# A change to a kernel

A Trainium2 kernel in raw Bass. Each change is traced through the code before it is run; then its result is given, and at the end why.

## The inputs

The reference program's inputs, by name, type and shape:

~~~text
x: float32 [8, 64, 512]
ctx_1024: float32 [8, 1601, 256]
L0_xattn_Wq: float32 [512, 2048]
L0_xattn_Wk: float32 [256, 2048]
L0_xattn_Wv: float32 [256, 2048]
L0_xattn_Wo: float32 [2048, 512]
L0_xattn_gq: float32 [128]
L0_xattn_gk: float32 [128]
L0_attn_w_attn: float32 [512, 1536]
L0_attn_b_attn: float32 [1536]
L0_attn_w_proj: float32 [512, 512]
L0_attn_b_proj: float32 [512]
L0_ffn_w_gate_up: float32 [4096, 512]
L0_ffn_w_proj: float32 [512, 2048]
~~~

## The kernel

This version passes the check below. Parts that the changes do not touch are left out, as marked.

~~~python
import itertools
from contextlib import ExitStack
import concourse.bass as bass
import numpy as np
from concourse import mybir
F32 = mybir.dt.float32
F32R = mybir.dt.float32r
BF16 = mybir.dt.bfloat16
ALU = mybir.AluOpType
ACT = mybir.ActivationFunctionType
AX_X = mybir.AxisListType.X
P = 128
BANK = 512
# ... lines 14 to 16 left out
        self.nc, self.at, self.end = nc, start, end
    def take(self, name, shape, dt=F32):
        size = int(np.prod(shape[1:])) * mybir.dt.size(dt)
        size = -(-size // 32) * 32
        assert self.at + size <= self.end, (name, self.at, size, self.end)
        t = self.nc.alloc_sbuf_tensor_at(name, shape, dt, offset=self.at)
        self.at += size
        return t
def products(pe, dst, l_hi, l_lo, r_hi, r_lo, first, last):
    pe.matmul(dst, l_hi, r_hi, start=first, stop=False)
    pe.matmul(dst, l_hi, r_lo, start=False, stop=False)
    return pe.matmul(dst, l_lo, r_hi, start=False, stop=last)
def low_part(dve, lo, src, hi):
    return dve.tensor_tensor(lo, src, hi.bitcast(F32), ALU.subtract)
def perceiver_block(nc, x, ctx, ctxT, wq, wk, wkT, wv, wo, gq, gk, w_attn, b_qk, b_v, w_proj, b_proj,
                    wguT, wpT, out):
    B, TQ, DM = x.shape
    TK, CD = ctx.shape[1], ctx.shape[2]
    HD = gq.shape[0]
    H = wq.shape[1] // HD
    NT = B * TQ
    MT = NT // P
    KD = DM // P
    KC = CD // P
    HQ = H * TQ
    GH = BANK // HD
    NG = H // GH
    TT = -(-TK // P)
    SH = 16
    SD = DM // SH
    FF = wpT.shape[0]
    FT = FF // P
    NJ = FF // BANK
    NQK = 2 * DM // P
# ... lines 51 to 54 left out
    with ExitStack() as whole:
# ... lines 56 to 58 left out
        def bank(i, n=1):
            return ps[:, i * BANK:(i + n) * BANK]
# ... lines 61 to 67 left out
        ident = lasting.take("ident", [P, P])
        neg_half = lasting.take("neg_half", [P, 16])
        resid = lasting.take("resid", [P, MT, DM])
        gain = lasting.take("gain", [P, 1])
        gk_col = lasting.take("gk_col", [P, 1])
# ... lines 73 to 92 left out
        work = Region(nc, keys_end, top)
# ... lines 94 to 113 left out
        N = len(tiles)
        PART = 8
        LAST = (B - 1) * TT
# ... lines 117 to 133 left out
        work = Region(nc, keys_end, top)
# ... lines 135 to 178 left out
        pc_hi0 = value_work.take("pc_hi0", [P, KC, B, TQ], F32R)
# ... lines 180 to 182 left out
        assert value_work.at == w_at
# ... lines 184 to 187 left out
        pc_lo = value_work.take("pc_lo", [P, NH3, KC, B, TQ], F32R)
        attn_end = keys_end + 102 * KIB
        assert value_work.at <= attn_end
        attn_weights = Region(nc, attn_end, top)
        wa_hi = attn_weights.take("wa_hi", [P, 2, KD, BANK], F32R)
        wa_lo = attn_weights.take("wa_lo", [P, 2, KD, BANK], F32R)
# ... lines 194 to 206 stand in the diff
        bias_qk = work.take("bias_qk", [P, NQK])
        mask = work.take("mask", [P, TQ])
        mask_b = work.take("mask_b", [P, TQ])
        row_max = work.take("row_max", [P, 2, SH])
        row_scale = work.take("row_scale", [P, 2, SH])
        p_diag = work.take("p_diag", [P, 2, SH, P])
        pT = work.take("pT", [P, 4, BANK])
        wa_raw3 = work.take("wa_raw3", [P, KD, BANK])
        over = Region(nc, lasting_end, keys_end)
        w_bf = over.take("w_bf", [P, 3 * NJ, 4, BANK], BF16)
        wa_raw2 = over.take("wa_raw2", [P, KD, BANK])
        over_pc_raw0 = pc_raw0[:].rearrange("p b k n -> p (b k n)").rearrange("p (k n) -> p k n", k=2 * KD)
        wa_raw = (over_pc_raw0[:, 0:KD], over_pc_raw0[:, KD:2 * KD], wa_raw2[:], wa_raw3[:])
# ... lines 220 to 226 stand in the diff
        hT_hi = work.take("hT_hi", [P, 2, BANK], F32R)
        hT_lo = work.take("hT_lo", [P, 2, BANK], F32R)
        h_sq = work.take("h_sq", [P, 2, BANK])
        sq_sum = work.take("sq_sum", [P, BANK])
# ... lines 231 to 257 left out
        consts = sem("consts")
# ... lines 259 to 301 left out
        w_bf_in = sem("w_bf_in")
        wa_hi_done, wa_lo_done = sem("wa_hi_done"), sem("wa_lo_done")
        mask_done = sem("mask_done")
        x1_done = sem("x1_done")
        qk_mm, qk_biased = sem("qk_mm"), sem("qk_biased")
        v_mm, v_biased = sem("v_mm"), sem("v_biased")
        causal_mm, causal_scaled, causal_max, causal_shift, causal_exped = (
            sem("causal_mm"), sem("causal_scaled"), sem("causal_max"), sem("causal_shift"), sem("causal_exped"))
        causal_sum, causal_rec, diag_top, diag_low = (
            sem("causal_sum"), sem("causal_rec"), sem("diag_top"), sem("diag_low"))
        pT_turned, pT_copied, attend_mm = sem("pT_turned"), sem("pT_copied"), sem("attend_mm")
        aT_hi_done, aT_lo_done, biased = sem("aT_hi_done"), sem("aT_lo_done"), sem("biased")
        proj_mm, x2_done = sem("proj_mm"), sem("x2_done")
        wide_dve, wide_act, wide_pool = sem("wide_dve"), sem("wide_act"), sem("wide_pool")
# ... lines 316 to 339 left out
        def context_before(u):
            if u in EARLY_CN.values():
                return None
            return max(v for v in range(u) if v not in EARLY_CN.values() and v % 3 == u % 3) if u >= 3 else None
# ... lines 344 to 355 left out
        for f in range(FT):
            j, fc = f // 4, f % 4
            if fc == 0:
# ... lines 359 to 364 stand in the diff
            pe.wait_ge(wide_act, i + 1)
            pe.wait_ge(wide_pool, 3 * min(i + 1, 2) + 2 * late)
            if late:
                pe.wait_ge(wide_dve, late)
        GATE_BANKS, UP_BANKS = (0, 6), (1, 7)
        Q_BANKS, T_BANKS, F_BANKS = (7, 0, 1), (2, 3), (4, 5, 6)
        NQT = NG * MT
        WK_STEPS = (1, 3, 5, 7, 8, 10, 11, 13)
# ... lines 373 to 379 stand in the diff
        PW = BANK // P
        HPB = SH // 4
        width = GH * TQ
        def pe_program(pe):
            for m in range(MT):
                if m == 0:
                    pe.wait_ge(consts, 3)
# ... lines 387 to 389 left out
                for k in range(KD):
                    t = pe.transpose(bank(m % 2)[:, k * P:(k + 1) * P], q_n[:, m % 2, k * P:(k + 1) * P], ident[:])
# ... lines 392 to 405 left out
            def key_bank(s, g):
                kb, cols, i = g % 2, slice(g * BANK, (g + 1) * BANK), s % 4
# ... lines 408 to 412 left out
                for k in range(KC):
                    done = products(pe, bank(kb), cT_hi[:, i, k], cT_lo[:, i, k],
# ... lines 415 to 417 left out
            for n in range(NQT + 3):
                g, m = divmod(n, MT)
                if n < NQT:
                    cols = slice(m * P, (m + 1) * P)
# ... lines 422 to 427 left out
                    for k in range(KD):
                        if m == 0:
                            pe.wait_ge(wq_lo_done, KD * g + k + 1)
                        done = products(pe, bank(Q_BANKS[n % 3]), xT_hi[:, k, cols], xT_lo[:, k, cols],
# ... lines 432 to 451 left out
            def scores(s, half):
# ... lines 453 to 461 left out
                for k in range(KC):
                    done = products(pe, bank(S_BANK + half), cT_hi[:, i, k], cT_lo[:, i, k],
# ... lines 464 to 466 left out
            def denominators(v):
# ... lines 468 to 474 left out
                for half in range(2):
# ... lines 476 to 480 left out
                    done = pe.matmul(dst, ones[0:n], lo[:, hh], start=False, stop=v == N - 1)
# ... lines 482 to 484 left out
            def weighted_context(v, c2):
# ... lines 486 to 501 left out
                for half in range(2):
                    hh = slice(half * BANK, (half + 1) * BANK)
                    done = products(pe, bank(first + c2 * 2 + half), c_hi[:, cc], c_lo[:, cc], hi[:, hh], lo[:, hh], t == 0 or v == LAST + PART,
                                    t == TT - 1 or v == LAST + PART - 1)
                if c2 == 1 and v == LAST + PART:
                    done = denominators(v)
                done.then_inc(av_mm, 1)
            def last_context():
# ... lines 510 to 515 left out
                for half in range(2):
                    hh = slice(half * BANK, (half + 1) * BANK)
                    for c2 in range(KC):
                        cc = slice(c2 * P, (c2 + 1) * P)
                        done = products(pe, bank(PART_AV_BANK + c2 * 2 + half), c_hi[:, cc], c_lo[:, cc], hi[:, hh],
# ... lines 521 to 547 left out
            def value(head, b0, b1):
# ... lines 549 to 557 left out
                for k in range(KC):
                    sums_hi, sums_lo = (pc[:, b0:b1].rearrange("p b q -> p (b q)") for pc in (pc_hi[i][:, k], pc_lo[:, i, k]))
                    done = products(pe, bank(bk)[:, b0 * TQ:b1 * TQ], wv_hi[:, i, k], wv_lo[:, i, k], sums_hi, sums_lo,
# ... lines 561 to 563 left out
            def value_output(m, heads):
                cols = slice(m * P, (m + 1) * P)
                pe.wait_ge(oT_lo_done, heads[-1] + 1)
                pe.wait_ge(wo_lo_done, heads[-1] + 1)
                if heads[0] == 0 and O_BANK + m == PART_SUM_BANK + 1:
                    pe.wait_ge(sum_refined, 2 * (B - 1) + 3)
                for hd in heads:
                    done = products(pe, bank(O_BANK + m), oT_hi[:, hd % NH3, cols], oT_lo[:, hd % NH3, cols],
                                    wo_hi[:, hd % NH4], wo_lo[:, hd % NH4], hd == 0, hd == H - 1)
                if heads[-1] == H - 1:
                    done.then_inc(o_done, 1)
                elif len(heads) == 1 and m == MT - 1:
                    done.then_inc(wo_mm, 1)
            value(0, 0, B - 1)
            value(0, B - 1, B)
            value(1, 0, B)
            for head in range(H - NH3):
                for m in range(MT):
# ... lines 582 to 589 stand in the diff
                    pe.wait_ge(ln_lo, MT + m - 1)
                for k in range(KD):
                    t = pe.transpose(bank(2 + m % 2)[:, k * P:(k + 1) * P], normed[:, m % 2, k * P:(k + 1) * P],
                                     ident[:])
                t.then_inc(ln_turned, 1)
            def qk_chunk(m0, j):
                n, jj, i = j // PW, j % PW, QK_CHUNKS.index((m0, j))
                ws, toks = slice(jj * P, (jj + 1) * P), slice(m0 * P, (m0 + 2) * P)
                if j == 0:
                    pe.wait_ge(ln_lo, MT + m0 + 2)
                    pe.wait_ge(wa_lo_done, 2 * KD)
                if i < 2:
# ... lines 602 to 608 stand in the diff
                for k in range(KD):
# ... lines 610 to 628 stand in the diff
                    pe.wait_ge(ln_lo, MT + MT)
                else:
                    pe.wait_ge(causal_scaled, 4 * m)
                for j in range(HPB):
                    for r in range(4):
                        rows = slice(r * SD, (r + 1) * SD)
                        for half in range(2):
                            tk = slice(m * P + half * TQ, m * P + (half + 1) * TQ)
# ... lines 637 to 684 stand in the diff
                    pe.wait_ge(causal_scaled, 4 * MT)
                if m >= 2:
                    pe.wait_ge(ln_lo, 2 * MT + m - 1)
                for k in range(KD):
                    t = pe.transpose(bank(2 + m % 2)[:, k * P:(k + 1) * P], normed[:, m % 2, k * P:(k + 1) * P],
# ... lines 690 to 721 stand in the diff
                if f % 4 == 0:
# ... lines 723 to 729 stand in the diff
                if f == 0 and m0 == 2:
                    pe.wait_ge(ln_lo, 2 * MT + MT)
                if f == 1:
                    if up:
                        pe.wait_ge(x2_done, MT)
                    else:
                        pe.wait_ge(aT_lo_done, MT)
                if f >= 2:
                    if up:
                        pe.wait_ge(h_done, f - 1)
                    else:
                        pe.wait_ge(silu_done, f - 1)
                for k in range(KD):
                    pe.matmul(bank(bk)[:, toks], wt[:, blk, k, ws], zT_hi[:, k, toks], start=k == 0, stop=False)
                    done = pe.matmul(bank(bk)[:, toks], wt[:, blk, k, ws], zT_lo[:, k, toks],
                                     start=False, stop=k == KD - 1)
                if m1 == MT:
                    done.then_inc(up_mm if up else gate_mm, 1)
            def down(f):
# ... lines 749 to 751 left out
                for m in range(MT):
                    cols = slice(m * P, (m + 1) * P)
                    dst, w = bank(2 + m), wt[:, 3 * (f // 4) + 2, f % 4]
                    if f == 0:
                        if m < 2:
                            pe.wait_ge(ln_lo, 2 * MT + MT)
                        else:
                            pe.wait_ge(pT_copied, 4 * MT)
                    pe.matmul(dst, hT_hi[:, f % 2, cols], w, start=f == 0, stop=False)
                    done = pe.matmul(dst, hT_lo[:, f % 2, cols], w, start=False, stop=f == FT - 1)
                    if m == MT - 1 or f == FT - 1:
                        done.then_inc(down_mm, 1)
# ... lines 764 to 771 stand in the diff
                gate_or_up(f, 1, 2 if f < 2 else 0, MT)
                if f > 0:
                    down(f - 1)
# ... lines 775 to 777 left out
            for m in range(MT):
                cols = slice(m * P, (m + 1) * P)
                pe.matmul(bank(7)[:, m:m + 1], sq_sum[:, cols], ones_col[:], start=True, stop=False)
                done = pe.matmul(bank(7)[:, m:m + 1], h_sq[:, (FT - 1) % 2, cols], ones_col[:], start=False, stop=True)
            done.then_inc(ssq_mm, 1)
            down(FT - 1)
        def dve_program(dve):
            def stats(m, first, r):
                i = r * MT + m
                dve.wait_ge(*first)
                dve.bn_stats(stat[:, m, 0:6], resid[:, m, :]).then_inc(ln_stat, 1)
# ... lines 789 to 796 left out
            def low_turned(m, bk, hi, lo, r):
                cols = slice(m * P, (m + 1) * P)
                dve.wait_ge(ln_hi, r * MT + m + 1)
                low_part(dve, lo[:, :, cols], bank(bk).rearrange("p (k t) -> p k t", k=KD),
                         hi[:, :, cols]).then_inc(ln_lo, 1)
# ... lines 802 to 809 left out
            def low_wk(i):
                k, cols = i // NG, slice(i % NG * BANK, (i % NG + 1) * BANK)
# ... lines 812 to 840 left out
            for n in range(NQT + 3):
                g, m = divmod(n, MT)
                if n >= 3:
# ... lines 844 to 846 left out
                    cols = slice(mi * P, (mi + 1) * P)
# ... lines 848 to 1149 left out
            def low_wa(n, k):
                i = [(0, 0), (1, 0), (0, 1), (1, 1), (0, 2), (1, 2), (0, 3), (1, 3)].index((n, k)) \
                    if n < 2 else n * KD + k
                dve.wait_ge(wa_hi_done, i + 1)
                low_part(dve, wa_lo[:, n % 2, k], wa_raw[n][:, k], wa_hi[:, n % 2, k]).then_inc(wa_lo_done, 1)
# ... lines 1155 to 1164 left out
            for head in range(H):
                dve.wait_ge(oT_hi_done, head + 1)
                low_part(dve, oT_lo[:, head % NH3], bank(value_bank(head)), oT_hi[:, head % NH3]).then_inc(oT_lo_done, 1)
# ... lines 1168 to 1171 left out
                if head + 2 < H:
                    low_head_weights(head + 2)
                    low_pc(head + 2)
                if head == 1:
# ... lines 1176 to 1186 stand in the diff
                    dve.wait_ge(ln_turned, MT + m - 1)
                norm(m, normed[:, m % 2, :], 1)
            def value_bias(m):
                dve.wait_ge(v_mm, m + 1)
                if m == 0:
                    dve.wait_ge(bias_in[1], 16)
                dve.tensor_tensor(v_nat[:, m], bank(6 + m % 2), bias_v[:], ALU.add).then_inc(v_biased, 1)
            def causal_shifted(m):
                i = m % 2
                dve.wait_ge(causal_mm, m + 1)
                if m == 0:
                    dve.wait_ge(mask_done, 1)
                if m >= 2:
                    dve.wait_ge(diag_top, m - 1)
                    dve.wait_ge(diag_low, m - 1)
                for r in range(4):
                    dve.scalar_tensor_tensor(
                        out=sc[:, i].rearrange("p (j r) k -> p r j k", r=4)[:, r],
                        in0=bank(r)[:, 0:HPB * TQ].rearrange("p (j k) -> p j k", j=HPB),
                        scalar=float(SD) ** -0.5,
                        in1=mask[:].unsqueeze(1).broadcast_to([P, HPB, TQ]),
                        op0=ALU.mult, op1=ALU.add).then_inc(causal_scaled, 1)
# ... lines 1209 to 1221 stand in the diff
                    dve.wait_ge(consts, 12)
                if m >= 2:
# ... lines 1224 to 1287 stand in the diff
                dve.wait_ge(up_mm, f + 1)
                if f >= 2:
                    dve.wait_ge(h_squared, f - 1)
                dve.tensor_tensor(hT[:, i], silu[:, i], bank(UP_BANKS[i]), ALU.mult).then_inc(h_done, 1)
# ... lines 1292 to 1299 stand in the diff
            dve.tensor_scalar(h_rstd[:], bank(7)[:, 0:MT], 1.0 / FF, FFN_EPS, ALU.mult, ALU.add).then_inc(h_var, 1)
            dve.wait_ge(h_rstd_done, 1)
            for m in range(MT):
                dve.wait_ge(down_mm, FT - 1 + m + 1)
                dve.scalar_tensor_tensor(out=y_out[:, m], in0=bank(2 + m), scalar=h_rstd[:, m:m + 1],
                                         in1=resid[:, m, :], op0=ALU.mult, op1=ALU.add).then_inc(y_done, 1)
        def act_program(act):
            act.preload_act_table_set("natural_log_exp_and_others")
            def high_turned(m, bk, hi, r):
                act.wait_ge(ln_turned, r * MT + m + 1)
                act.copy(hi[:, :, m * P:(m + 1) * P], bank(bk).rearrange("p (k t) -> p k t", k=KD)).then_inc(ln_hi, 1)
            def high_wq(g, k):
# ... lines 1312 to 1315 left out
                act.copy(wq_hi[:, g % 2, k], wq_raw[:, g % 2, k]).then_inc(wq_hi_done, 1)
# ... lines 1317 to 1323 left out
            def high_wk(i):
                k, cols = i // NG, slice(i % NG * BANK, (i % NG + 1) * BANK)
# ... lines 1326 to 1402 left out
            def key_square(s, g):
# ... lines 1404 to 1412 left out
                for h in range(GH):
                    head = bank(g % 2)[0:n, h * HD:(h + 1) * HD]
                    done = act.activation(head, head, ACT.Square, accum_out=k_sum[0:n, i, g * GH + h:g * GH + h + 1])
# ... lines 1416 to 1586 left out
            for head in range(H):
# ... lines 1588 to 1590 left out
                act.copy(oT_hi[:, head % NH3], bank(value_bank(head))).then_inc(oT_hi_done, 1)
                if head + 2 < H:
# ... lines 1593 to 1595 left out
                if head >= 3 * GH:
                    for n in range(2):
                        high_wa(n, head - 3 * GH)
# ... lines 1599 to 1604 stand in the diff
                    act.wait_ge(bias_in[0], 16)
                act.activation(qkT[:, j, m0 * P:(m0 + 2) * P], bank(QK_BANKS[m0 // 2][j % 4])[:, 0:2 * P],
                               ACT.Identity, bias=bias_qk[:, j:j + 1]).then_inc(qk_biased, 1)
            def widen(blk, k):
                if blk == 0:
                    act.wait_ge(w_bf_in, 16)
                act.copy(wt[:, blk, k], w_bf[:, blk, k]).then_inc(wide_act, 1)
            for m in range(2):
                high_turned(m, 2 + m % 2, yT_hi, 1)
            for j in range(NQK // 2):
                qk_bias(0, j)
            for m in range(2, MT):
                high_turned(m, 2 + m % 2, yT_hi, 1)
            for j in range(NQK // 2, NQK):
# ... lines 1619 to 1621 left out
            causal_exp(0)
            qk_bias(2, 2)
            qk_bias(2, 3)
            for j in range(NQK // 2, NQK):
                if j < NQK // 2 + 2:
# ... lines 1627 to 1663 stand in the diff
                act.activation(silu[:, i], bank(GATE_BANKS[i]), ACT.Silu).then_inc(silu_done, 1)
                act.wait_ge(h_done, f + 1)
                if f >= 2:
                    act.wait_ge(down_mm, f - 1)
                act.copy(hT_hi[:, i], hT[:, i]).then_inc(h_hi_done, 1)
# ... lines 1669 to 1675 stand in the diff
            pool.memset(ident[:], 0.0).then_inc(consts, 1)
            pool.memset(neg_half[:], -0.5).then_inc(consts, 1)
            pool.wait_ge(consts, 1)
            pool.affine_select(out=ident[:], in_=ident[:], compare_op=ALU.not_equal, fill=1.0, base=0,
                               pattern=[[-1, P]], channel_multiplier=1).then_inc(consts, 1)
            pool.memset(group_ones[:], 0.0).then_inc(consts, 1)
            pool.wait_ge(consts, 4)
            for g in range(P // GROUP):
                gs = slice(g * GROUP, (g + 1) * GROUP)
                pool.memset(group_ones[gs, gs], 1.0).then_inc(consts, 1)
            pool.wait_ge(consts, 6)
            pool.memset(ones_col[:], 1.0).then_inc(consts, 1)
            def inverse_root(m, r):
                pool.wait_ge(ln_stat, 3 * (r * MT + m + 1))
                pool.tensor_tensor(stat[:, m, 7:8], stat[:, m, 7:8], neg_half[:, 0:1], ALU.pow).then_inc(ln_rstd, 1)
# ... lines 1691 to 1746 left out
            for m in range(MT):
                inverse_root(m, 1)
            def diagonal_low(m):
                i, hp = m % 2, slice(TQ, P)
                pool.wait_ge(causal_rec, m + 1)
                if m == 0:
                    pool.wait_ge(biased, MT)
                    pool.wait_ge(consts, 12)
                if m >= 2:
                    pool.wait_ge(pT_turned, 4 * (m - 1))
                pool.tensor_tensor(p_diag[hp, i, :, hp], sc[hp, i], row_scale[hp, i].unsqueeze(2).broadcast_to(
                    [TQ, SH, TQ]), ALU.mult).then_inc(diag_low, 1)
            def widen(blk, slots):
                for k in slots:
                    pool.tensor_scalar(wt[:, blk, k], w_bf[:, blk, k], 1.0, 0.0, ALU.mult, ALU.add).then_inc(
                        wide_pool, 1)
            for m in range(MT):
                if m == 0:
# ... lines 1765 to 1787 stand in the diff
                    pool.tensor_scalar(sq_sum[:], h_sq[:, 0], 1.0, 0.0, ALU.mult, ALU.add).then_inc(h_sq_added, 1)
# ... lines 1789 to 1795 stand in the diff
            pool.tensor_tensor(h_rstd[:], h_rstd[:], neg_half[:, 0:MT], ALU.pow).then_inc(h_rstd_done, 1)
        def sp_program(sp):
            def load_wq(g):
# ... lines 1799 to 1810 left out
            for m in range(MT):
                sp.dma_start(resid[:, m, :], x_rows[m * P:(m + 1) * P, :]).then_inc(x_in[m], 16)
# ... lines 1813 to 1975 left out
~~~

## The check

Each version is built for the chip and then run in the instruction-level simulator with its race detector on. The run must end, and the outputs must be finite and agree with the reference within bounds. A version can fail by a data race, a semaphore race, a deadlock, NaN or inf, wrong values, a read of memory that it has not written, or a refusal by the build. The simulator fills memory that was never written with NaN and refuses most reads of bytes that still belong to an earlier tile. The race detector takes semaphore waits and drains, with what follows from them, as order. Queue order serves between TensorE's matmuls and transposes, except in the row-tile case below; on another engine it does not order a compute instruction's write after an earlier compute instruction's read, whatever the distance. It also counts as data races, when nothing orders them, two engines on one PSUM bank and 32-partition quadrant, reads included; two matmuls from different row tiles of one tiling mode into one bank and quadrant; and two Pool instructions in which different Q7 cores both read or both write the same 16 partitions, the cores being counted from each operand's start partition. A wait on an engine's compute instruction covers its earlier compute instructions. Most reads of SBUF or PSUM bytes last written under another tensor's name are refused, padding included.

## Change 1, to the kernel above

~~~diff
--- before.py
+++ after.py
@@ -194,13 +194,13 @@
         normed = attn_weights.take("normed", [P, 2, DM])
         work = Region(nc, keys_end, attn_end)
         yT_hi = work.take("yT_hi", [P, KD, NT], F32R)
+        sc = work.take("sc", [P, 2, SH, TQ])
+        yT_lo_at = work.at
         yT_lo = work.take("yT_lo", [P, KD, NT], F32R)
-        qkT_at = work.at
         qkT = work.take("qkT", [P, NQK, NT])
         v_nat = work.take("v_nat", [P, MT, DM])
         aT_hi = work.take("aT_hi", [P, KD, NT], F32R)
         aT_lo = work.take("aT_lo", [P, KD, NT], F32R)
-        sc = work.take("sc", [P, 2, SH, TQ])
         assert value_work.at <= work.at
         bias_v = work.take("bias_v", [P, DM])
         bias_o = work.take("bias_o", [P, DM])
@@ -220,7 +220,7 @@
         work = Region(nc, keys_end, top)
         zT_hi = work.take("zT_hi", [P, KD, NT], F32R)
         zT_lo = work.take("zT_lo", [P, KD, NT], F32R)
-        assert work.at == qkT_at
+        assert work.at == yT_lo_at
         wt = work.take("wt", [P, 3 * NJ, 4, BANK], F32R)
         silu = work.take("silu", [P, 2, BANK])
         hT = work.take("hT", [P, 2, BANK])
@@ -359,6 +359,11 @@
                 widen_order.append(3 * j + 2)
             elif fc < 3 and j + 1 < NJ:
                 widen_order.append(3 * (j + 1) + fc - 1)
+        def late_block(f):
+            j, fc = f // 4, f % 4
+            if fc == 0:
+                return 3 * j + 2 if f > 0 else None
+            return 3 * (j + 1) + fc - 1 if fc < 3 and j + 1 < NJ else None
         def widen_done(pe, blk):
             i = widen_order.index(blk)
             late = max(i - 1, 0)
@@ -373,7 +378,8 @@
         S_BANK, AV_BANK, PART_AV_BANK, PART_SUM_BANK, O_BANK = 2, 4, 0, 6, 4
         WHOLE = 2
         QK_BANKS = ((0, 1, 4, 5), (4, 5, 6, 7))
-        A_BANKS = (6, 0)
+        A_BANKS, OUT_BANKS = (6, 0), (1, 7)
+        BY_HEADS = (1, 3)
         QK_CHUNKS = [(m0, j) for m0 in (0, 2) for j in range(NQK)]
         def value_bank(head):
             return AV_BANK if head == 0 else (head + 1) % 2
@@ -582,8 +588,10 @@
                     value_output(m, [head])
                 for h in (2,) if head == 0 else (3, 4) if head == 1 else (head + 3,):
                     value(h, 0, B)
-            for m, heads in ((0, (13, 14)), (1, (13, 14)), (0, (15,)), (1, (15,)), (2, (13, 14, 15)), (3, (13, 14, 15))):
-                value_output(m, heads)
+            for m in range(2):
+                value_output(m, (13, 14))
+                value_output(m, (15,))
+            value_output(2, (13, 14, 15))
             def y_turn(m):
                 pe.wait_ge(ln_norm, MT + m + 1)
                 if m >= 2:
@@ -602,7 +610,9 @@
                     pe.wait_ge(oT_lo_done, H - i)
                 elif i < 4:
                     pe.wait_ge(x1_done, i - 1)
-                elif m0 == 2 and j in (2, 3):
+                elif m0 == 2 and j < 2:
+                    pe.wait_ge(qk_biased, i - 1)
+                elif m0 == 2 and j < 4:
                     pe.wait_ge(x1_done, j + 1)
                 else:
                     pe.wait_ge(qk_biased, i - 3)
@@ -610,19 +620,21 @@
                     done = products(pe, bank(QK_BANKS[m0 // 2][j % 4])[:, 0:2 * P], wa_hi[:, n, k, ws], wa_lo[:, n, k, ws],
                                     yT_hi[:, k, toks], yT_lo[:, k, toks], k == 0, k == KD - 1)
                 done.then_inc(qk_mm, 1)
-            def values(m):
+            def values(m, parts):
                 bk = 6 + m % 2
                 cols = slice(m * P, (m + 1) * P)
-                if m == 0:
-                    pe.wait_ge(wa_lo_done, 3 * KD)
-                if m < 2:
-                    pe.wait_ge(qk_biased, 2 * NQK)
-                else:
-                    pe.wait_ge(v_biased, m - 1)
-                for k in range(KD):
+                if parts[0] == 0:
+                    if m == 0:
+                        pe.wait_ge(wa_lo_done, 3 * KD)
+                    if m < 2:
+                        pe.wait_ge(qk_biased, 2 * NQK - 1 + m)
+                    else:
+                        pe.wait_ge(v_biased, m - 1)
+                for k in parts:
                     done = products(pe, bank(bk), yT_hi[:, k, cols], yT_lo[:, k, cols], wa_hi[:, 0, k], wa_lo[:, 0, k],
                                     k == 0, k == KD - 1)
-                done.then_inc(v_mm, 1)
+                if parts[-1] == KD - 1:
+                    done.then_inc(v_mm, 1)
             def causal_scores(m):
                 pe.wait_ge(qk_biased, NQK if m < 2 else 2 * NQK)
                 if m == 0:
@@ -637,48 +649,48 @@
                             dst = ps[half * TQ:(half + 1) * TQ, r * BANK + j * TQ:r * BANK + (j + 1) * TQ]
                             done = pe.matmul(dst, qkT[rows, j, tk], qkT[rows, NQK // 2 + j, tk], start=True, stop=True)
                 done.then_inc(causal_mm, 1)
-            def attend(m):
-                for step in range(5):
-                    if step < 4:
-                        g, tb = step, 4 + step % 2
-                        if step == 0:
-                            pe.wait_ge(diag_top, m + 1)
-                            pe.wait_ge(diag_low, m + 1)
-                        if m == 0 and step < 2:
-                            pe.wait_ge(qk_biased, 2 * NQK)
-                        else:
-                            pe.wait_ge(pT_copied, 4 * m + step - 1)
-                        for h in range(4):
-                            t = pe.transpose(bank(tb)[:, h * P:(h + 1) * P], p_diag[:, m % 2, 4 * g + h, :], ident[:])
-                        t.then_inc(pT_turned, 1)
-                    if step >= 1:
-                        g = step - 1
-                        pe.wait_ge(pT_copied, 4 * m + g + 1)
-                        if g == 0:
-                            pe.wait_ge(v_biased, max(m + 1, MT - 1))
-                            if m == 1:
-                                pe.wait_ge(causal_scaled, 4 * MT)
-                            elif m > 1:
-                                pe.wait_ge(aT_lo_done, m - 1)
-                        for h in range(4):
-                            head = 4 * g + h
-                            done = pe.matmul(
-                                bank(A_BANKS[m % 2])[h * SD:(h + 1) * SD, g * P:(g + 1) * P],
-                                v_nat[:, m, head * SD:(head + 1) * SD], pT[:, g, h * P:(h + 1) * P],
-                                start=True, stop=True)
-                        done.then_inc(attend_mm, 1)
-            def output(m):
+            def p_turn(m, g):
+                if g == 0:
+                    pe.wait_ge(diag_top, m + 1)
+                    pe.wait_ge(diag_low, m + 1)
+                if m == 0 and g < 2:
+                    pe.wait_ge(qk_biased, 2 * NQK)
+                else:
+                    pe.wait_ge(pT_copied, 4 * m + g - 1)
+                for h in range(4):
+                    t = pe.transpose(bank(4 + g % 2)[:, h * P:(h + 1) * P], p_diag[:, m % 2, 4 * g + h, :], ident[:])
+                t.then_inc(pT_turned, 1)
+            def attend(m, g):
+                pe.wait_ge(pT_copied, 4 * m + g + 1)
+                if g == 0:
+                    pe.wait_ge(v_biased, max(m + 1, MT - 1))
+                    if m == 1:
+                        pe.wait_ge(causal_scaled, 4 * MT)
+                    elif m > 1:
+                        pe.wait_ge(aT_lo_done, m - 1)
+                for h in range(4):
+                    head = 4 * g + h
+                    done = pe.matmul(
+                        bank(A_BANKS[m % 2])[h * SD:(h + 1) * SD, g * P:(g + 1) * P],
+                        v_nat[:, m, head * SD:(head + 1) * SD], pT[:, g, h * P:(h + 1) * P],
+                        start=True, stop=True)
+                done.then_inc(attend_mm, 1)
+            def output(m, parts):
                 cols = slice(m * P, (m + 1) * P)
-                pe.wait_ge(aT_lo_done, m + 1)
-                if m == 0:
-                    pe.wait_ge(wa_lo_done, 4 * KD)
-                    pe.wait_ge(v_biased, MT)
-                else:
-                    pe.wait_ge(x2_done, m)
-                for k in range(KD):
-                    done = products(pe, bank(7), aT_hi[:, k, cols], aT_lo[:, k, cols], wa_hi[:, 1, k], wa_lo[:, 1, k],
-                                    k == 0, k == KD - 1)
-                done.then_inc(proj_mm, 1)
+                if parts[0] == 0:
+                    pe.wait_ge(aT_lo_done, m + 1)
+                    if m == 0:
+                        pe.wait_ge(wa_lo_done, 4 * KD)
+                        pe.wait_ge(causal_scaled, 4 * MT)
+                    elif m == 1:
+                        pe.wait_ge(v_biased, MT)
+                    else:
+                        pe.wait_ge(x2_done, m - 1)
+                for k in parts:
+                    done = products(pe, bank(OUT_BANKS[m % 2]), aT_hi[:, k, cols], aT_lo[:, k, cols],
+                                    wa_hi[:, 1, k], wa_lo[:, 1, k], k == 0, k == KD - 1)
+                if parts[-1] == KD - 1:
+                    done.then_inc(proj_mm, 1)
             def z_turn(m):
                 pe.wait_ge(ln_norm, 2 * MT + m + 1)
                 if m == 0:
@@ -690,32 +702,57 @@
                                      ident[:])
                 t.then_inc(ln_turned, 1)
             y_turn(0)
+            value_output(3, (13, 14))
             y_turn(1)
+            value_output(3, (15,))
             for j in range(NQK // 2):
                 qk_chunk(0, j)
             y_turn(2)
             y_turn(3)
             for j in range(NQK // 2, NQK):
                 qk_chunk(0, j)
+            qk_chunk(2, 0)
             causal_scores(0)
-            for j in range(NQK // 2):
+            for j in range(1, NQK // 2):
                 qk_chunk(2, j)
             causal_scores(1)
             for j in range(NQK // 2, NQK):
                 qk_chunk(2, j)
-            values(0)
+            every = range(KD)
+            values(0, every)
             causal_scores(2)
-            values(1)
-            values(2)
+            values(1, every)
             causal_scores(3)
-            values(3)
-            for m in range(MT):
-                attend(m)
-                if m >= 1:
-                    output(m - 1)
-                if m >= 2:
-                    z_turn(m - 2)
-            output(MT - 1)
+            values(2, every)
+            p_turn(0, 0)
+            p_turn(0, 1)
+            values(3, (0, 1))
+            attend(0, 0)
+            p_turn(0, 2)
+            attend(0, 1)
+            p_turn(0, 3)
+            values(3, (2,))
+            attend(0, 2)
+            attend(0, 3)
+            for m in range(1, MT):
+                p_turn(m, 0)
+                p_turn(m, 1)
+                if m == 1:
+                    values(3, (3,))
+                else:
+                    output(m - 2, (2, 3))
+                attend(m, 0)
+                p_turn(m, 2)
+                attend(m, 1)
+                p_turn(m, 3)
+                if m == MT - 1:
+                    z_turn(0)
+                output(m - 1, (0, 1))
+                attend(m, 2)
+                attend(m, 3)
+            output(MT - 2, (2, 3))
+            z_turn(1)
+            output(MT - 1, every)
             def gate_or_up(f, up, m0, m1):
                 bk, blk = (UP_BANKS if up else GATE_BANKS)[f % 2], 3 * (f // 4) + up
                 ws, toks = slice(f % 4 * P, (f % 4 + 1) * P), slice(m0 * P, m1 * P)
@@ -723,7 +760,7 @@
                     widen_done(pe, blk)
                 if f == 0 and m0 == 0:
                     if up:
-                        pe.wait_ge(causal_scaled, 4 * MT)
+                        pe.wait_ge(x2_done, MT - 1)
                     else:
                         pe.wait_ge(aT_lo_done, MT)
                     pe.wait_ge(ln_lo, 2 * MT + 2)
@@ -764,8 +801,8 @@
             gate_or_up(0, 0, 0, 2)
             z_turn(MT - 2)
             gate_or_up(0, 1, 0, 2)
+            gate_or_up(1, 0, 0, 2)
             z_turn(MT - 1)
-            gate_or_up(1, 0, 0, 2)
             gate_or_up(1, 1, 0, 2)
             for f in range(FT):
                 gate_or_up(f, 0, 2 if f < 2 else 0, MT)
@@ -1176,11 +1213,12 @@
                     divide_parts(2)
                     divide_parts(3)
                 if head >= 3 * GH:
-                    for n in range(2):
+                    for n in range(2 if head < H - 1 else 1):
                         low_wa(n, head - 3 * GH)
             def add_value_output(m):
                 dve.wait_ge(o_done, m + 1)
                 dve.tensor_tensor(resid[:, m, :], resid[:, m, :], bank(O_BANK + m), ALU.add).then_inc(x1_done, 1)
+            def y_stats(m):
                 stats(m, (x1_done, m + 1), 1)
             def y_normalise(m):
                 if m >= 2:
@@ -1209,13 +1247,17 @@
                 dve.wait_ge(causal_scaled, 4 * (m + 1))
                 dve.tensor_reduce(row_max[:, i], sc[:, i], AX_X, ALU.max).then_inc(causal_max, 1)
                 dve.wait_ge(causal_max, m + 1)
-                dve.tensor_tensor(sc[:, i], sc[:, i], row_max[:, i].unsqueeze(2).broadcast_to([P, SH, TQ]),
-                                  ALU.subtract).then_inc(causal_shift, 1)
+                if m in BY_HEADS:
+                    dve.tensor_scalar(row_max[:, i], row_max[:, i], -1.0, None, ALU.mult).then_inc(causal_shift, 1)
+                else:
+                    dve.tensor_tensor(sc[:, i], sc[:, i], row_max[:, i].unsqueeze(2).broadcast_to([P, SH, TQ]),
+                                      ALU.subtract).then_inc(causal_shift, 1)
             def causal_probs(m):
                 i, hp = m % 2, slice(0, TQ)
                 dve.wait_ge(causal_exped, m + 1)
-                dve.tensor_reduce(row_scale[:, i], sc[:, i], AX_X, ALU.add).then_inc(causal_sum, 1)
-                dve.wait_ge(causal_sum, m + 1)
+                if m not in BY_HEADS:
+                    dve.tensor_reduce(row_scale[:, i], sc[:, i], AX_X, ALU.add).then_inc(causal_sum, 1)
+                    dve.wait_ge(causal_sum, m // 2 + 1)
                 dve.reciprocal(row_scale[:, i], row_scale[:, i]).then_inc(causal_rec, 1)
                 dve.wait_ge(causal_rec, m + 1)
                 if m == 0:
@@ -1224,64 +1266,79 @@
                     dve.wait_ge(pT_turned, 4 * (m - 1))
                 dve.tensor_tensor(p_diag[hp, i, :, hp], sc[hp, i], row_scale[hp, i].unsqueeze(2).broadcast_to(
                     [TQ, SH, TQ]), ALU.mult).then_inc(diag_top, 1)
+            def low_aT(m):
+                cols = slice(m * P, (m + 1) * P)
+                dve.wait_ge(aT_hi_done, m + 1)
+                low_part(dve, aT_lo[:, :, cols], bank(A_BANKS[m % 2]).rearrange("p (k t) -> p k t", k=KD),
+                         aT_hi[:, :, cols]).then_inc(aT_lo_done, 1)
             def output(m):
                 dve.wait_ge(proj_mm, m + 1)
                 dve.wait_ge(biased, m + 1)
-                dve.tensor_tensor(resid[:, m, :], resid[:, m, :], bank(7), ALU.add).then_inc(x2_done, 1)
+                dve.tensor_tensor(resid[:, m, :], resid[:, m, :], bank(OUT_BANKS[m % 2]), ALU.add).then_inc(x2_done, 1)
+            def z_stats(m):
                 stats(m, (x2_done, m + 1), 2)
             def z_normalise(m):
                 if m >= 2:
                     dve.wait_ge(ln_turned, 2 * MT + m - 1)
                 norm(m, normed[:, m % 2, :], 2)
-            dve.wait_ge(consts, 14)
-            dve.tensor_copy(mask[TQ:P], mask_b[TQ:P]).then_inc(mask_done, 1)
             add_value_output(0)
+            y_stats(0)
             add_value_output(1)
             y_normalise(0)
+            y_stats(1)
+            low_wa(1, KD - 1)
             y_normalise(1)
+            low_turned(0, 2, yT_hi, yT_lo, 1)
             add_value_output(2)
-            low_turned(0, 2, yT_hi, yT_lo, 1)
             low_turned(1, 3, yT_hi, yT_lo, 1)
+            y_stats(2)
             add_value_output(3)
+            y_stats(3)
             y_normalise(2)
             y_normalise(3)
             low_turned(2, 2, yT_hi, yT_lo, 1)
             low_turned(3, 3, yT_hi, yT_lo, 1)
+            dve.wait_ge(consts, 14)
+            dve.tensor_copy(mask[TQ:P], mask_b[TQ:P]).then_inc(mask_done, 1)
             causal_shifted(0)
             causal_probs(0)
             for k in range(KD):
                 low_wa(2, k)
             causal_shifted(1)
             value_bias(0)
+            causal_shifted(2)
             causal_probs(1)
             value_bias(1)
-            causal_shifted(2)
             value_bias(2)
+            causal_shifted(3)
+            causal_probs(2)
             for k in range(KD):
                 low_wa(3, k)
+            low_aT(0)
             value_bias(3)
-            causal_shifted(3)
-            for m in range(MT):
-                if m + 2 < MT:
-                    causal_probs(m + 2)
-                dve.wait_ge(aT_hi_done, m + 1)
-                cols = slice(m * P, (m + 1) * P)
-                low_part(dve, aT_lo[:, :, cols], bank(A_BANKS[m % 2]).rearrange("p (k t) -> p k t", k=KD),
-                         aT_hi[:, :, cols]).then_inc(aT_lo_done, 1)
-                if m >= 2:
-                    z_normalise(m - 2)
-                if m >= 1:
-                    output(m - 1)
-                if m >= 3:
-                    low_turned(m - 3, 2 + (m - 3) % 2, zT_hi, zT_lo, 2)
-            z_normalise(MT - 2)
-            low_turned(MT - 3, 2 + (MT - 3) % 2, zT_hi, zT_lo, 2)
-            output(MT - 1)
-            z_normalise(MT - 1)
-            low_turned(MT - 2, 2 + (MT - 2) % 2, zT_hi, zT_lo, 2)
-            low_turned(MT - 1, 2 + (MT - 1) % 2, zT_hi, zT_lo, 2)
+            low_aT(1)
+            output(0)
+            causal_probs(3)
+            z_stats(0)
+            low_aT(2)
+            z_normalise(0)
+            output(1)
+            z_stats(1)
+            z_normalise(1)
+            low_turned(0, 2, zT_hi, zT_lo, 2)
+            low_aT(3)
+            output(2)
+            z_stats(2)
+            low_turned(1, 3, zT_hi, zT_lo, 2)
+            z_normalise(2)
+            output(3)
+            z_stats(3)
+            low_turned(2, 2, zT_hi, zT_lo, 2)
+            z_normalise(3)
+            low_turned(3, 3, zT_hi, zT_lo, 2)
             dve.wait_ge(proj_mm, MT)
             dve.wait_ge(attend_mm, 4 * MT)
+            dve.tensor_copy(wt[:, 2, 0], w_bf[:, 2, 0]).then_inc(wide_dve, 1)
             for f in range(FT):
                 i = f % 2
                 dve.wait_ge(silu_done, f + 1)
@@ -1292,8 +1349,7 @@
                 dve.wait_ge(h_hi_done, f + 1)
                 dve.wait_ge(h_done, f + 1)
                 low_part(dve, hT_lo[:, i], hT[:, i], hT_hi[:, i]).then_inc(h_lo_done, 1)
-                fc = f % 4
-                blk = 3 * (f // 4) + 2 if fc == 0 else 3 * (f // 4 + 1) + fc - 1 if fc < 3 and f // 4 + 1 < NJ else None
+                blk = late_block(f)
                 if blk is not None:
                     dve.tensor_copy(wt[:, blk, 0], w_bf[:, blk, 0]).then_inc(wide_dve, 1)
             dve.wait_ge(ssq_mm, 1)
@@ -1599,6 +1655,14 @@
             def causal_exp(m):
                 act.wait_ge(causal_shift, m + 1)
                 act.activation(sc[:, m % 2], sc[:, m % 2], ACT.Exp).then_inc(causal_exped, 1)
+            def causal_exp_heads(m, heads):
+                act.wait_ge(causal_shift, m + 1)
+                for h in heads:
+                    row = sc[:, m % 2, h]
+                    done = act.activation(row, row, ACT.Exp, bias=row_max[:, m % 2, h:h + 1],
+                                          accum_out=row_scale[:, m % 2, h:h + 1])
+                if heads[-1] == SH - 1:
+                    done.then_inc(causal_exped, 1)
             def qk_bias(m0, j):
                 act.wait_ge(qk_mm, QK_CHUNKS.index((m0, j)) + 1)
                 if (m0, j) == (0, 0):
@@ -1627,37 +1691,55 @@
                     high_wa(2, 2 * (j - NQK // 2))
                     high_wa(2, 2 * (j - NQK // 2) + 1)
                 qk_bias(2, j)
-            causal_exp(1)
             for k in range(KD):
                 high_wa(3, k)
+            causal_exp_heads(1, range(SH))
             causal_exp(2)
-            for m in range(MT):
-                for g in range(4):
-                    act.wait_ge(pT_turned, 4 * m + g + 1)
-                    if m > 0:
-                        act.wait_ge(attend_mm, 4 * (m - 1) + g + 1)
-                    act.copy(pT[:, g], bank(4 + g % 2)).then_inc(pT_copied, 1)
-                if m == 0:
-                    causal_exp(3)
-                if m + 2 == MT - 1:
-                    act.activation(gk_col[:], gain[:], ACT.Silu)
+            def copy_turned(m, g):
+                act.wait_ge(pT_turned, 4 * m + g + 1)
+                if m > 0:
+                    act.wait_ge(attend_mm, 4 * (m - 1) + g + 1)
+                act.copy(pT[:, g], bank(4 + g % 2)).then_inc(pT_copied, 1)
+            def high_aT(m):
                 act.wait_ge(attend_mm, 4 * (m + 1))
                 act.copy(aT_hi[:, :, m * P:(m + 1) * P], bank(A_BANKS[m % 2]).rearrange("p (k t) -> p k t", k=KD)).then_inc(
                     aT_hi_done, 1)
-                if m >= 2:
-                    if m == 2:
-                        act.wait_ge(causal_mm, MT)
-                    widen(m - 2, 1)
-                if m >= 3:
-                    act.wait_ge(v_mm, MT)
-                    high_turned(m - 3, 2 + (m - 3) % 2, zT_hi, 2)
-            high_turned(MT - 3, 2 + (MT - 3) % 2, zT_hi, 2)
-            high_turned(MT - 2, 2 + (MT - 2) % 2, zT_hi, 2)
-            high_turned(MT - 1, 2 + (MT - 1) % 2, zT_hi, 2)
+            for g in range(4):
+                copy_turned(0, g)
+            causal_exp_heads(3, range(0, 4))
+            high_aT(0)
+            copy_turned(1, 0)
+            copy_turned(1, 1)
+            causal_exp_heads(3, range(4, 8))
+            copy_turned(1, 2)
+            copy_turned(1, 3)
+            causal_exp_heads(3, range(8, 12))
+            high_aT(1)
+            copy_turned(2, 0)
+            copy_turned(2, 1)
+            causal_exp_heads(3, range(12, 16))
+            act.activation(gk_col[:], gain[:], ACT.Silu)
+            copy_turned(2, 2)
+            copy_turned(2, 3)
+            high_aT(2)
+            copy_turned(3, 0)
+            copy_turned(3, 1)
+            act.wait_ge(v_mm, MT)
+            widen(0, 1)
+            copy_turned(3, 2)
+            copy_turned(3, 3)
+            high_turned(0, 2, zT_hi, 2)
+            high_aT(3)
+            act.wait_ge(causal_mm, MT)
+            widen(1, 1)
+            high_turned(1, 3, zT_hi, 2)
+            widen(2, 2)
+            high_turned(2, 2, zT_hi, 2)
+            high_turned(3, 3, zT_hi, 2)
             act.wait_ge(proj_mm, MT)
             act.wait_ge(attend_mm, 4 * MT)
             for f in range(FT):
-                i, fc = f % 2, f % 4
+                i = f % 2
                 act.wait_ge(gate_mm, f + 1)
                 if f >= 2:
                     act.wait_ge(h_done, f - 1)
@@ -1669,7 +1751,7 @@
                 if f >= 2:
                     act.wait_ge(h_sq_added, f - 1)
                 act.activation(h_sq[:, i], hT[:, i], ACT.Square).then_inc(h_squared, 1)
-                blk = 3 * (f // 4) + 2 if fc == 0 else 3 * (f // 4 + 1) + fc - 1 if fc < 3 and f // 4 + 1 < NJ else None
+                blk = late_block(f)
                 if blk is not None:
                     widen(blk, 2)
         def pool_program(pool):
@@ -1765,23 +1847,25 @@
                     pool.wait_ge(ln_lo, MT + MT)
                     pool.wait_ge(bias_in[2], 16)
                 pool.tensor_tensor(resid[:, m, :], resid[:, m, :], bias_o[:], ALU.add).then_inc(biased, 1)
-            diagonal_low(0)
-            for m in range(MT):
-                if m + 1 < MT:
-                    diagonal_low(m + 1)
-                if m >= 2:
-                    pool.wait_ge(diag_low, min(m + 2, MT))
-                    inverse_root(m - 2, 2)
-                    if m == 2:
-                        pool.wait_ge(causal_mm, MT)
-                        pool.wait_ge(w_bf_in, 16)
-                    widen(m - 2, (0, 2, 3))
-            inverse_root(MT - 2, 2)
-            inverse_root(MT - 1, 2)
+            for m in range(3):
+                diagonal_low(m)
+            pool.wait_ge(v_mm, MT)
+            pool.wait_ge(w_bf_in, 16)
+            pool.wait_ge(diag_low, 3)
+            widen(0, (0, 2, 3))
+            pool.wait_ge(wide_pool, 3)
+            diagonal_low(3)
+            pool.wait_ge(diag_low, 4)
+            inverse_root(0, 2)
+            pool.wait_ge(causal_mm, MT)
+            widen(1, (0, 2, 3))
+            inverse_root(1, 2)
+            widen(2, (1, 3))
+            inverse_root(2, 2)
+            inverse_root(3, 2)
             pool.wait_ge(proj_mm, MT)
             pool.wait_ge(attend_mm, 4 * MT)
             for f in range(FT):
-                fc = f % 4
                 if f < FT - 1:
                     pool.wait_ge(h_squared, f + 1)
                 if f == 0:
@@ -1789,7 +1873,7 @@
                 elif f < FT - 1:
                     pool.wait_ge(h_sq_added, f)
                     pool.tensor_tensor(sq_sum[:], sq_sum[:], h_sq[:, f % 2], ALU.add).then_inc(h_sq_added, 1)
-                blk = 3 * (f // 4) + 2 if fc == 0 else 3 * (f // 4 + 1) + fc - 1 if fc < 3 and f // 4 + 1 < NJ else None
+                blk = late_block(f)
                 if blk is not None:
                     widen(blk, (1, 3))
             pool.wait_ge(h_var, 1)
~~~

### Trace

1. The hunks, in order.
- Layout: `sc` moves between `yT_hi` and `yT_lo`. `wt` now starts at `yT_lo_at`.
- `late_block(f)`: block 2 is no longer late.
- Banks: `OUT_BANKS = (1, 7)`, `BY_HEADS = (1, 3)`.
- PE: `value_output(3, ..)` falls between the y turns. The waits for chunks (2,0) and (2,1) change, `values` and `output` take parts, and `attend` is split into `p_turn` and `attend`. Gate/up waits change.
- DVE: `low_wa(1, 3)` is deferred, stats are split off, `row_max` is negated for m = 1, 3, the order is new, and `wt[:, 2, 0]` is copied early.
- ACT: `causal_exp_heads` is added and the tail is interleaved. Pool: diagonals 0 to 2, widen 0, diagonal 3, then the inverse roots and widens.

2. Layout. H=16, GH=4, KD=4, MT=4, TQ=64, NT=512. `yT_hi` is 8192 bytes, `sc` 2·16·64·4 = 8192, `yT_lo` 8192, `qkT` 16384, and `v_nat`, `aT_hi`, `aT_lo` 8192 each. `zT_hi` lies on `yT_hi` and `zT_lo` on `sc`. `wt` starts at +16384 as before, so the totals do not grow and the assert holds. Block 0 lies on `yT_lo`, 1 and 2 on `qkT`, 3 on `v_nat`, 4 on `aT_hi`, 5 on `aT_lo`.

3. Can `zT_lo` overwrite a live `sc`? The last readers are `causal_probs(3)` on DVE and `diagonal_low(3)` on Pool. Pool runs `pool.wait_ge(diag_low, 4)` before `inverse_root(0, 2)`. The chain then goes through normalise, `z_turn(0)` and `high_turned(0, ..)` to `low_turned(0, ..)`. The ACT exps are covered by `causal_exped` 4. Closed.

4. Blocks 0 to 2. Pool and ACT both wait `v_mm` 4 before block 0 and before `zT_hi`, which ends every read of `yT_hi` and `yT_lo`. Both wait `causal_mm` 4 before block 1, so `qkT` is free. DVE writes slot 0 of block 2 after its own `causal_mm` 4 in `causal_shifted(3)`. Does DVE know that `w_bf` has landed? Pool's `w_bf_in` wait precedes `inverse_root(0, 2)`, on which the DVE normalise depends, and ACT's `widen(0, 1)` precedes `high_turned(0)`, whose `ln_hi` DVE waits. Ordered. Blocks 3, 4 and 5 come after `proj_mm` 4 and `attend_mm` 16.

5. Widen counts. Block 2 has index 2 and late 1, so it wants `wide_act` 3, `wide_pool` 6+2 = 8 and `wide_dve` 1. Pool gives 3+3+2 = 8, ACT 3, DVE 1. Slots 0, 2, 1 and 3 are each written once. `late_block(1)` = 3 and `late_block(4)` = 5 keep the old order.

6. QK banks. Chunk (2,0), index 8, takes bank 4, last used by index 6: `qk_biased` 7 = i−1. Index 9 takes bank 5, last used by index 7: 8. Index 12 waits 9, the bias of index 8. `causal_scores(0)` still waits 8, and no printed later ACT instruction is needed first.

7. Values. Bank 6 waits `qk_biased` 15 (index 14), bank 7 waits 16, then `v_biased` 1 and 2. `values(3)` opens on k=0 in bank 7 and is interleaved with transposes in 4/5 and attends in 6 and 0. Per the Trainium skill's PSUM page, a first matmul clears bits only in its own 2 KiB bank, so the partial sum survives. `output` in bank 1 or 7 is likewise safe.

8. The softmax by heads. For m=1, `causal_shift` reaches 2 on the negated `row_max`; ACT computes exp(sc + bias) with its sum in `row_scale[:, 1, h]`. The operands are [P,64] and [P,1], legal for ACT. DVE's reciprocal waits `causal_exped` 2. For m=3, could ACT overwrite `row_scale` slot 1 while it is read? `causal_shifted(3)` waits `diag_top` and `diag_low` 2 before it raises `causal_shift` to 4. `row_max` slot 1 is rewritten only after DVE waited `causal_exped` 2 in `causal_probs(1)`. The sum count m//2+1 gives 1 and 2 for m=0 and 2. `causal_shifted(2)` needs only slot 0, released by diagonals 1.

9. First attend trip. `p_turn(0,0)` and `p_turn(0,1)` wait `qk_biased` 16. `attend(0,0)` waits `pT_copied` 1 and `v_biased` 3, and DVE reaches `value_bias(2)` before `causal_probs(2)`. The latter needs `pT_turned` 4; PE reaches it through `pT_copied` 2, which ACT gives after `causal_exp(2)`. No cycle.

10. Middle trip. `low_aT(0)` precedes `value_bias(3)`, which needs `v_mm` 4 from `values(3, (3,))`, after `p_turn(1,1)`. `output(0, (0,1))` waits `aT_lo_done` 1, `wa_lo_done` 16 and `causal_scaled` 16. DVE `output(0)` wants `proj_mm` 1, given after `p_turn(2,1)`, which needs `diag_top` and `diag_low` 3 and `pT_copied` 8; all precede. `causal_probs(3)` then needs ACT heads 12 to 15, after copies (2,0) and (2,1): turned 10, attends 6. Met.

11. Last trip. `p_turn(3,0)` needs `diag_low` 4; Pool is first held by `v_mm` 4 (met) and `w_bf_in`. SP's waits for that load are left out. `z_turn(0)` needs `low_aT(2)` and `inverse_root(0,2)`, neither of which needs trip 3's later attends. `output(2)` waits `x2_done` 1 for bank 1. `attend(3,2)` needs copy 15, issued after `widen(0,1)`. `output(3)` needs `aT_lo_done` 4, behind `low_turned(0)`, whose ACT half follows copy (3,3), already possible. `x2_done` 2 clears bank 7. Up(0) in bank 1 waits `x2_done` 3, gate(0) in bank 0 waits `aT_lo_done` 4. No cycle on the printed lines.

12. Pool cores. `diagonal_low` starts at partition 64, so its cores differ from those of a full-height widen. `wait_ge(diag_low, 3)`, `wait_ge(wide_pool, 3)` and `wait_ge(diag_low, 4)` stand at each of the three crossings. Closed.

13. Y phase. `y_turn(0)` needs only x1 of m=0 and its statistics; `o_done` 1 comes before it. `low_wa(1,3)` keeps its place in the (n,k) order and gives `wa_lo_done` 8 with no wait on a QK chunk. `add_value_output(3)` needs `o_done` 4, which follows `y_turn(1)`; DVE has normalised 1 before that. No cycle.

14. Is `yT_hi` or `yT_lo` written while `value_output(3, ..)` still reads `oT` and `wo`? ACT's `high_turned(0, ..)` follows only `y_turn(0)`, so heads 13 to 15 of m=3 are not ordered before it. The same holds for DVE's `low_turned(0, ..)`, and for `low_wa(1,3)` reading `pc_raw0` beside `high_turned(0)`. Whether these buffers share bytes depends on the left-out `value_work` takes. `yT_hi` covers +0 to 8 KiB and `yT_lo` now +16 to 24 KiB. The printed lines decide neither way. `qkT` is written only after chunk (0,0), which PE issues after all value work.

15. Weighing. Every printed count, bank and reuse closes. The riskiest visible new access is `zT_lo` over `sc`, closed by `pool.wait_ge(diag_low, 4)`. The open place is the unseen address overlap of step 14: if it fails, it does so as a data race. The forecast is a pass.

Verdict before the run: it passes the check (chance of passing: 75 in 100).

### Result

The version passed the check. It also gave the right result on a Trainium2 chip.

## Why change 1 passed

A near version failed with a data race:

~~~text
RaceCondition: Serialization hazard (Pool instruction with Q7 core 4 reading SBUF partitions 64-79 then Pool instruction with Q7 core 0 reading SBUF partitions 64-79): the earlier instruction is Pool instruction #79 and engine Pool is only synchronized with Pool instructions through #76 when the current instruction issues; two Q7 cores both reading, or both writing, the same 16 SBUF partitions at the same time can corrupt data and hang the Pool engine (seen on trn2 hardware). Make the Pool engine wait for the earlier instruction's completion before it issues the current one.
Earlier instruction:
[cut]
~~~

From that version to this one:

~~~diff
--- before.py
+++ after.py
@@ -1854,4 +1854,5 @@
             pool.wait_ge(diag_low, 3)
             widen(0, (0, 2, 3))
+            pool.wait_ge(wide_pool, 3)
             diagonal_low(3)
             pool.wait_ge(diag_low, 4)
~~~

The easiest place to break is Pool's new order. `diagonal_low` works on `hp = slice(TQ, P)`, so its operands start at partition 64, while `widen` and `inverse_root` start at 0. The settled rule, shown in the message, counts Q7 cores from the operand's start partition. Core 4 of a full-height `widen` and core 0 of `diagonal_low` therefore both read partitions 64-79, and queue order on Pool does not separate them.

The near version went from `widen(0, (0, 2, 3))` straight to `diagonal_low(3)`. Pool was synchronized only through #76, and the earlier reader was #79. That gap of three matches the three widen instructions after `pool.wait_ge(diag_low, 3)`; the pair is likely the last of them and `diagonal_low(3)`, since the printed part of the message names neither. The added `pool.wait_ge(wide_pool, 3)` waits for all three. The other crossings are held by `pool.wait_ge(biased, MT)`, `pool.wait_ge(diag_low, 3)` and `pool.wait_ge(diag_low, 4)`.

The last of these also protects `zT_lo`, now laid over `sc`: no z normalisation can proceed before the fourth low diagonal is complete, and `causal_probs(3)` precedes it on DVE with its completion in the same chain through `diag_top` and `p_turn(3, 0)`. The before version of this change ran `diagonal_low(3)` ahead of its first `widen`, behind `pool.wait_ge(diag_low, min(m + 2, MT))`.

The trace in hindsight. The forecast was right. Step 12 decided it, naming `wait_ge(wide_pool, 3)` between the widen and `diagonal_low(3)`. Its "each of the three crossings" is false: there are four, the first from the `biased` adds into `diagonal_low(0)`, closed by `pool.wait_ge(biased, MT)`. Step 7's "attends in 6 and 0" is false: between the parts of `values(3)` only `attend(0, g)` runs, in bank 6; `attend(1, 0)` in bank 0 comes after part 3. Step 13's "needs only x1 of m=0 and its statistics" is false too: DVE runs `add_value_output(1)` before `y_normalise(0)`, so `y_turn(0)` also depends on `o_done` 2, which PE gives before it in `value_output(1, (15,))`. None of these alters the outcome. Step 14 rested on left-out `value_work` takes; the pass settles that the checker found no race there, without showing the addresses. Step 11 left open SP's waits for `w_bf_in`; the run ended, so they form no deadlock.

To carry over. When Pool instructions are reordered, compare the operands' start partitions and check for a completion wait or an explicit drain at every crossing, such as from a full-height operand starting at 0 to one starting at 64, where different Q7 cores both read or both write the same 16 partitions, even when both only read the shared partitions.
